# A change to a kernel

A Trainium2 kernel in Tile. Each change is traced through the code before it is run; then its result is given, and at the end why.

## The reference

~~~python
import numpy as np
import jax
import jax.numpy as jnp
def _softmax(x, axis=-1):
    return jax.nn.softmax(x, axis=axis)
def _gelu(x):
    return jax.nn.gelu(x, approximate=True)
def _silu(x):
    return jax.nn.silu(x)
def _sigmoid(x):
    return jax.nn.sigmoid(x)
def _layernorm(x, axis=-1, eps=1e-05):
    m = jnp.mean(x, axis=axis, keepdims=True)
    v = jnp.var(x, axis=axis, keepdims=True)
    return (x - m) / jnp.sqrt(v + eps)
def _scatter_add(tgt, idx, src, axis=0):
    return tgt.at[idx].add(src)
def _segment_sum(src, seg, n):
    return jax.ops.segment_sum(src, seg, n)
kernel_name = 'mk_seq_postln_d1_jaxref_r4_4009cc'
def setup_inputs(seed: int=0):
    np.random.seed(seed)
    _w = jnp.asarray
    def _L0_attn_setup():
        import jax, jax.numpy as jnp
        import numpy as np
        D_MODEL = 256
        NHEAD = 16
        HEAD_DIM = D_MODEL // NHEAD
        B, L = (4, 1024)
        LN_EPS = 1e-05
        def _retention(v, lam):
            def step(state, v_t):
                state = lam[None, :, None] * state + v_t
                return (state, state)
            v_l_first = jnp.swapaxes(v, 0, 1)
            init = jnp.zeros(v_l_first.shape[1:], dtype=v.dtype)
            _, states = jax.lax.scan(step, init, v_l_first)
            return jnp.swapaxes(states, 0, 1)
        key = jax.random.key(seed)
        ks = jax.random.split(key, 8)
        x = jax.random.normal(ks[0], (B, L, D_MODEL), dtype=jnp.float32)
        sin = jnp.zeros((L, HEAD_DIM), dtype=jnp.float32)
        cos = jnp.zeros((L, HEAD_DIM), dtype=jnp.float32)
        decay = jax.random.uniform(ks[1], (NHEAD, 2, 1), dtype=jnp.float32)
        scale = 0.02
        Wq = jax.random.normal(ks[2], (D_MODEL, D_MODEL), dtype=jnp.float32) * scale
        Wv = jax.random.normal(ks[3], (D_MODEL, D_MODEL), dtype=jnp.float32) * scale
        Wo = jax.random.normal(ks[4], (D_MODEL, D_MODEL), dtype=jnp.float32) * scale
        Wg = jax.random.normal(ks[5], (D_MODEL, D_MODEL), dtype=jnp.float32) * scale
        ln_g = jnp.ones((D_MODEL,), dtype=jnp.float32)
        ln_b = jnp.zeros((D_MODEL,), dtype=jnp.float32)
        return {'x': x, 'sin': sin, 'cos': cos, 'decay': decay, 'Wq': Wq, 'Wv': Wv, 'Wo': Wo, 'Wg': Wg, 'ln_g': ln_g, 'ln_b': ln_b}
    _L0_attn_in = _L0_attn_setup()
    def _L0_ffn_setup():
        import jax, jax.numpy as jnp
        import numpy as np
        TOP_K = 2
        N_EXPERTS = 8
        key = jax.random.key(seed)
        k_x, k_g, k_w1, k_w2 = jax.random.split(key, 4)
        B, S, d_in, d_hid, d_out, E = (8, 512, 256, 512, 256, N_EXPERTS)
        s_gate = float(np.sqrt(6.0 / (d_in + E)))
        s_w1 = float(np.sqrt(6.0 / (d_in + d_hid)))
        s_w2 = float(np.sqrt(6.0 / (d_hid + d_out)))
        x = jax.random.normal(k_x, (B, S, d_in), dtype=jnp.float32)
        gate_W = jax.random.uniform(k_g, (d_in, E), jnp.float32, -s_gate, s_gate)
        W1 = jax.random.uniform(k_w1, (E, d_in, d_hid), jnp.float32, -s_w1, s_w1)
        b1 = jnp.zeros((E, d_hid), jnp.float32)
        W2 = jax.random.uniform(k_w2, (E, d_hid, d_out), jnp.float32, -s_w2, s_w2)
        b2 = jnp.zeros((E, d_out), jnp.float32)
        return {'x': x, 'gate_W': gate_W, 'W1': W1, 'b1': b1, 'W2': W2, 'b2': b2}
    _L0_ffn_in = _L0_ffn_setup()
    _d = {'L0_attn_x': _L0_attn_in['x'], 'L0_attn_sin': _L0_attn_in['sin'], 'L0_attn_cos': _L0_attn_in['cos'], 'L0_attn_decay': _L0_attn_in['decay'], 'L0_attn_Wq': _L0_attn_in['Wq'], 'L0_attn_Wv': _L0_attn_in['Wv'], 'L0_attn_Wo': _L0_attn_in['Wo'], 'L0_attn_Wg': _L0_attn_in['Wg'], 'L0_attn_ln_g': _L0_attn_in['ln_g'], 'L0_attn_ln_b': _L0_attn_in['ln_b'], 'L0_ffn_gate_W': _L0_ffn_in['gate_W'], 'L0_ffn_W1': _L0_ffn_in['W1'], 'L0_ffn_b1': _L0_ffn_in['b1'], 'L0_ffn_W2': _L0_ffn_in['W2'], 'L0_ffn_b2': _L0_ffn_in['b2']}
    _x0 = _d['L0_attn_x']
    _d['L0_attn_x'] = jax.random.normal(jax.random.fold_in(jax.random.key(seed), 1), (2, 4096, 256), dtype=_x0.dtype)
    del _x0
    return _d
def reference(L0_attn_x, L0_attn_sin, L0_attn_cos, L0_attn_decay, L0_attn_Wq, L0_attn_Wv, L0_attn_Wo, L0_attn_Wg, L0_attn_ln_g, L0_attn_ln_b, L0_ffn_gate_W, L0_ffn_W1, L0_ffn_b1, L0_ffn_W2, L0_ffn_b2):
    def _L0_attn_ref(x, sin, cos, decay, Wq, Wv, Wo, Wg, ln_g, ln_b):
        import jax, jax.numpy as jnp
        import numpy as np
        D_MODEL = 256
        NHEAD = 16
        HEAD_DIM = D_MODEL // NHEAD
        B, L = (4, 1024)
        LN_EPS = 1e-05
        def _retention(v, lam):
            def step(state, v_t):
                state = lam[None, :, None] * state + v_t
                return (state, state)
            v_l_first = jnp.swapaxes(v, 0, 1)
            init = jnp.zeros(v_l_first.shape[1:], dtype=v.dtype)
            _, states = jax.lax.scan(step, init, v_l_first)
            return jnp.swapaxes(states, 0, 1)
        del sin, cos
        Bx, Lx, D = x.shape
        H = decay.shape[0]
        Dh = D // H
        q = (x @ Wq.T).reshape(Bx, Lx, H, Dh)
        v = (x @ Wv.T).reshape(Bx, Lx, H, Dh)
        lam = decay[:, 1, 0]
        state = _retention(v, lam)
        y = (q * state).reshape(Bx, Lx, D)
        mu = jnp.mean(y, axis=-1, keepdims=True)
        var = jnp.mean(jnp.square(y - mu), axis=-1, keepdims=True)
        y = (y - mu) * jax.lax.rsqrt(var + LN_EPS) * ln_g + ln_b
        gate = jax.nn.silu(x @ Wg.T)
        y = y * gate
        return y @ Wo.T
    def _L0_ffn_ref(x, gate_W, W1, b1, W2, b2):
        import jax, jax.numpy as jnp
        import numpy as np
        TOP_K = 2
        N_EXPERTS = 8
        E = W1.shape[0]
        d_in = x.shape[-1]
        d_out = W2.shape[-1]
        x_flat = x.reshape(-1, d_in)
        logits = x_flat @ gate_W
        gates = jax.nn.softmax(logits, axis=-1)
        tk_g, tk_i = jax.lax.top_k(gates, TOP_K)
        tk_g = tk_g / (jnp.sum(tk_g, axis=-1, keepdims=True) + 1e-08)
        cw = jnp.sum(jax.nn.one_hot(tk_i, E, dtype=x.dtype) * tk_g[..., None], axis=1)
        out = x_flat
        for e in range(E):
            h = jax.nn.relu(x_flat @ W1[e] + b1[e])
            out = out + cw[:, e:e + 1] * (h @ W2[e] + b2[e])
        return out.reshape(x.shape[:-1] + (d_out,))
    x = L0_attn_x
    x = _layernorm(x + _L0_attn_ref(x, L0_attn_sin, L0_attn_cos, L0_attn_decay, L0_attn_Wq, L0_attn_Wv, L0_attn_Wo, L0_attn_Wg, L0_attn_ln_g, L0_attn_ln_b), axis=-1)
    x = _layernorm(x + _L0_ffn_ref(x, L0_ffn_gate_W, L0_ffn_W1, L0_ffn_b1, L0_ffn_W2, L0_ffn_b2), axis=-1)
    return x
_drawn_inputs = setup_inputs
def setup_inputs(seed=0):
    import zlib
    import numpy as np
    out = dict(_drawn_inputs(seed))
    spreads = {'L0_attn_sin': (0.0, 0.1),
     'L0_attn_cos': (0.0, 0.1),
     'L0_attn_ln_g': (1.0, 0.6),
     'L0_attn_ln_b': (0.0, 0.57),
     'L0_ffn_b1': (0.0, 0.268),
     'L0_ffn_b2': (0.0, 0.1)}
    factors = {}
    for name, (base, spread) in spreads.items():
        noise = np.random.default_rng([zlib.crc32(name.encode()), seed]).standard_normal(out[name].shape)
        drawn = base * np.exp(spread * noise) if base else spread * noise
        out[name] = jnp.asarray(drawn.astype(out[name].dtype))
    for name, factor in factors.items():
        out[name] = (out[name] * factor).astype(out[name].dtype)
    return out
~~~

## The kernel

This version passes the check below.

~~~python
from contextlib import ExitStack
import concourse.bass as bass
import concourse.tile as tile
from concourse import mybir
from concourse.bass import ts
from concourse.masks import make_identity
from concourse._compat import with_exitstack
FP = mybir.dt.float32
AF = mybir.ActivationFunctionType
ALU = mybir.AluOpType
AX = mybir.AxisListType
P = 128
TB = 512
NT = TB // P
EPS = 1e-5
@with_exitstack
def kernel_body(
    ctx: ExitStack,
    tc: tile.TileContext,
    x: bass.AP,
    decay: bass.AP,
    wqT: bass.AP,
    wvT: bass.AP,
    wgT: bass.AP,
    woT: bass.AP,
    ln_g: bass.AP,
    ln_b: bass.AP,
    gate_w: bass.AP,
    w1: bass.AP,
    b1: bass.AP,
    w2: bass.AP,
    b2: bass.AP,
    out: bass.AP,
):
    nc = tc.nc
    B, L, D = x.shape
    H = decay.shape[0]
    E, _, F = w1.shape
    NC = D // P
    NF = F // P
    NB = B * L // TB
    BPS = L // TB
    DH = D // H
    xb = x.rearrange("b (n t p) d -> (b n) p t d", t=NT, p=P)
    ob = out.rearrange("b (n t p) d -> (b n) p t d", t=NT, p=P)
    const = ctx.enter_context(tc.tile_pool(name="const", bufs=1))
    work = ctx.enter_context(tc.tile_pool(name="work", bufs=2))
    small = ctx.enter_context(tc.tile_pool(name="small", bufs=2))
    ps_a = ctx.enter_context(tc.tile_pool(name="ps_a", bufs=3, space=bass.MemoryType.PSUM))
    ps_h = ctx.enter_context(tc.tile_pool(name="ps_h", bufs=3, space=bass.MemoryType.PSUM))
    ps_o = ctx.enter_context(tc.tile_pool(name="ps_o", bufs=2, space=bass.MemoryType.PSUM))
    x_tiles = {}
    def load_x(i):
        t = work.tile([P, NT, D], FP, tag="x", name=f"x_{i}", bufs=3)
        nc.sync.dma_start(out=t, in_=xb[i])
        x_tiles[i] = t
    load_x(0)
    def load_square(name, w):
        t = const.tile([P, NC, D], FP, tag=name, name=name)
        nc.sync.dma_start(out=t, in_=w.rearrange("(c p) o -> p c o", p=P))
        return t
    lam_row = const.tile([1, H], FP, tag="lam_row", name="lam_row")
    nc.scalar.dma_start(out=lam_row, in_=decay[:, 1, :].rearrange("h x -> x h"))
    wv_sb = load_square("wv_sb", wvT)
    wq_sb = load_square("wq_sb", wqT)
    wg_sb = load_square("wg_sb", wgT)
    wo_sb = load_square("wo_sb", woT)
    lng_sb = const.tile([P, NC], FP, tag="lng", name="lng_sb")
    nc.scalar.dma_start(out=lng_sb, in_=ln_g)
    lnb_sb = const.tile([P, NC], FP, tag="lnb", name="lnb_sb")
    nc.scalar.dma_start(out=lnb_sb, in_=ln_b)
    gw_sb = const.tile([P, NC, E], FP, tag="gw", name="gw_sb")
    nc.scalar.dma_start(out=gw_sb, in_=gate_w.rearrange("(c p) e -> p c e", p=P))
    b1_sb = const.tile([P, E * NF], FP, tag="b1", name="b1_sb")
    nc.scalar.dma_start(out=b1_sb, in_=b1)
    b2_sb = const.tile([E, D], FP, tag="b2", name="b2_sb")
    nc.scalar.dma_start(out=b2_sb, in_=b2)
    w1_sb, w2_sb = [], []
    for e in range(E):
        t = const.tile([P, NC, F], FP, tag=f"w1_{e}", name=f"w1_{e}")
        nc.scalar.dma_start(out=t, in_=w1[e].rearrange("(c p) f -> p c f", p=P))
        w1_sb.append(t)
        t = const.tile([P, NF, D], FP, tag=f"w2_{e}", name=f"w2_{e}")
        nc.scalar.dma_start(out=t, in_=w2[e].rearrange("(c p) d -> p c d", p=P))
        w2_sb.append(t)
    if NB > 1:
        load_x(1)
    ident = const.tile([P, P], FP, tag="ident", name="ident")
    make_identity(nc, ident)
    ones_d = const.tile([P, P], FP, tag="ones_d", name="ones_d")
    nc.vector.memset(ones_d, 1.0 / D)
    eps_sb = const.tile([P, 1], FP, tag="eps", name="eps_sb")
    nc.vector.memset(eps_sb, EPS)
    rank_sb = const.tile([P, NT, E], FP, tag="rank", name="rank_sb")
    for e in range(E):
        nc.vector.memset(rank_sb[:, :, e : e + 1], float(E - e))
    lam_ch = const.tile([1, H, DH], FP, tag="lam_ch", name="lam_ch")
    nc.vector.tensor_copy(lam_ch, lam_row.unsqueeze(2).broadcast_to([1, H, DH]))
    lam_flat = lam_ch.rearrange("x h d -> x (h d)")
    lam_ps = ps_a.tile([P, TB], FP, tag="pa", name="lam_ps")
    for c in range(NC):
        nc.tensor.transpose(lam_ps[:, c : c + 1], lam_flat[:, ts(c, P)], ident[:1, :1])
    lam_col = const.tile([P, NC], FP, tag="lam_col", name="lam_col")
    nc.vector.tensor_copy(lam_col, lam_ps[:, :NC])
    ones_t = const.tile([P, TB], FP, tag="ones_t", name="ones_t")
    nc.vector.memset(ones_t, 1.0)
    lam_sb = const.tile([P, NC, TB], FP, tag="lam", name="lam_sb")
    for c in range(NC):
        nc.vector.tensor_scalar_mul(lam_sb[:, c, :], ones_t, lam_col[:, c : c + 1])
    def rstd_of(var, name):
        n = var.shape[1]
        std = small.tile([P, n, 1], FP, tag="std", name=f"std_{name}")
        nc.scalar.activation(std, var, AF.Sqrt, bias=eps_sb)
        r = small.tile([P, n, 1], FP, tag="rstd", name=f"rstd_{name}")
        nc.vector.reciprocal(r, std)
        return r
    def layernorm_rows(src, dst, name):
        mv = small.tile([P, NT, 2], FP, tag="mv", name=f"mv_{name}")
        for t in range(NT):
            st = small.tile([P, 6], FP, tag="bnst", name=f"bnst_{name}_{t}", bufs=4)
            nc.vector.bn_stats(st, src[:, t, :])
            nc.vector.bn_aggr(mv[:, t, :], st)
        r = rstd_of(mv[:, :, 1:2], name)
        for t in range(NT):
            nc.vector.tensor_scalar(
                dst[:, t, :], src[:, t, :], mv[:, t, 0:1], r[:, t, :], ALU.subtract, ALU.mult
            )
    def columns_of(src, dst, name):
        for c in range(NC):
            pt = ps_a.tile([P, TB], FP, tag="pa", name=f"pt_{name}_{c}")
            for t in range(NT):
                nc.tensor.transpose(pt[:, ts(t, P)], src[:, t, ts(c, P)], ident)
            if c % 2 == 0:
                nc.vector.tensor_copy(dst[:, c, :], pt)
            else:
                nc.scalar.copy(dst[:, c, :], pt)
    def project(w, xT, o, name):
        ps = ps_a.tile([P, TB], FP, tag="pa", name=name)
        for c in range(NC):
            nc.tensor.matmul(
                ps, w[:, c, ts(o, P)], xT[:, c, :], start=(c == 0), stop=(c == NC - 1)
            )
        return ps
    def mean_over_channels(src, name):
        ps = ps_a.tile([P, TB], FP, tag="pa", name=name)
        for c in range(NC):
            nc.tensor.matmul(ps, ones_d, src[:, c, :], start=(c == 0), stop=(c == NC - 1))
        return ps
    states = {}
    routed = {}
    def attention(i):
        x_t = x_tiles.pop(i)
        xT = work.tile([P, NC, TB], FP, tag="xT", name=f"xT_{i}")
        columns_of(x_t, xT, f"x_{i}")
        yield
        state = work.tile([P, NC, TB], FP, tag="state", name=f"state_{i}")
        for o in range(NC):
            v_ps = project(wv_sb, xT, o, f"v_{i}_{o}")
            first = i % BPS == 0
            nc.vector.tensor_tensor_scan(
                state[:, o, :],
                lam_sb[:, o, :],
                v_ps,
                0.0 if first else states[i - 1][:, o, TB - 1 : TB],
                ALU.mult,
                ALU.add,
            )
        states[i] = state
        yield
        y = work.tile([P, NC, TB], FP, tag="y", name=f"y_{i}")
        for o in range(NC):
            q_ps = project(wq_sb, xT, o, f"q_{i}_{o}")
            nc.vector.tensor_tensor(y[:, o, :], q_ps, state[:, o, :], ALU.mult)
        yield
        gate = work.tile([P, NC, TB], FP, tag="gate", name=f"gate_{i}")
        for o in range(NC):
            g_ps = project(wg_sb, xT, o, f"g_{i}_{o}")
            nc.scalar.activation(gate[:, o, :], g_ps, AF.Sigmoid)
            nc.vector.tensor_tensor(gate[:, o, :], g_ps, gate[:, o, :], ALU.mult)
        yield
        mu_ps = mean_over_channels(y, f"mu_{i}")
        sq = work.tile([P, NC, TB], FP, tag="sq", name=f"sq_{i}", bufs=1)
        for c in range(NC):
            nc.vector.tensor_tensor(y[:, c, :], y[:, c, :], mu_ps, ALU.subtract)
            nc.gpsimd.tensor_tensor(sq[:, c, :], y[:, c, :], y[:, c, :], ALU.mult)
        yield
        var_ps = mean_over_channels(sq, f"var_{i}")
        rs = work.tile([P, TB], FP, tag="rs", name=f"rs_{i}", bufs=1)
        nc.scalar.activation(rs, var_ps, AF.Sqrt, bias=eps_sb)
        nc.vector.reciprocal(rs, rs)
        for c in range(NC):
            nc.vector.tensor_tensor(y[:, c, :], y[:, c, :], rs, ALU.mult)
            nc.vector.tensor_scalar(
                y[:, c, :], y[:, c, :], lng_sb[:, c : c + 1], lnb_sb[:, c : c + 1],
                ALU.mult, ALU.add,
            )
            nc.gpsimd.tensor_tensor(y[:, c, :], y[:, c, :], gate[:, c, :], ALU.mult)
        yield
        r = work.tile([P, NT, D], FP, tag="r", name=f"r_{i}", bufs=1)
        for t in range(NT):
            o_ps = ps_a.tile([P, TB], FP, tag="pa", name=f"ao_{i}_{t}")
            for c in range(NC):
                nc.tensor.matmul(
                    o_ps[:, :D], y[:, c, ts(t, P)], wo_sb[:, c, :],
                    start=(c == 0), stop=(c == NC - 1),
                )
            nc.vector.tensor_tensor(r[:, t, :], o_ps[:, :D], x_t[:, t, :], ALU.add)
        yield
        x1 = work.tile([P, NT, D], FP, tag="x1", name=f"x1_{i}")
        layernorm_rows(r, x1, f"a{i}")
        yield
        x1T = work.tile([P, NC, TB], FP, tag="x1T", name=f"x1T_{i}")
        columns_of(x1, x1T, f"x1_{i}")
        yield
        lg_ps = ps_a.tile([P, NT, E], FP, tag="pa", name=f"lg_{i}")
        for t in range(NT):
            for c in range(NC):
                nc.tensor.matmul(
                    lg_ps[:, t, :], x1T[:, c, ts(t, P)], gw_sb[:, c, :],
                    start=(c == 0), stop=(c == NC - 1),
                )
        def stat(name):
            return small.tile([P, NT, 1], FP, tag=name, name=f"{name}_{i}")
        def row(name):
            return small.tile([P, NT, E], FP, tag=name, name=f"{name}_{i}")
        def wide(s):
            return s.broadcast_to([P, NT, E])
        m = stat("m")
        nc.vector.tensor_reduce(m, lg_ps, AX.X, ALU.max)
        g = row("g")
        nc.vector.tensor_tensor(g, lg_ps, wide(m), ALU.subtract)
        nc.scalar.activation(g, g, AF.Exp)
        den = stat("den")
        nc.vector.tensor_reduce(den, g, AX.X, ALU.add)
        nc.vector.reciprocal(den, den)
        nc.vector.tensor_tensor(g, g, wide(den), ALU.mult)
        yield
        def largest(src, name):
            top = stat(f"top{name}")
            nc.vector.tensor_reduce(top, src, AX.X, ALU.max)
            eq = row(f"eq{name}")
            nc.vector.tensor_tensor(eq, src, wide(top), ALU.is_equal)
            nc.vector.tensor_tensor(eq, eq, rank_sb, ALU.mult)
            best = stat(f"best{name}")
            nc.vector.tensor_reduce(best, eq, AX.X, ALU.max)
            hot = row(f"hot{name}")
            nc.vector.tensor_tensor(hot, eq, wide(best), ALU.is_equal)
            return top, hot
        top1, hot1 = largest(g, "1")
        rest = row("rest")
        nc.vector.scalar_tensor_tensor(rest, hot1, -2.0, g, ALU.mult, ALU.add)
        top2, hot2 = largest(rest, "2")
        yield
        tot = stat("tot")
        nc.vector.tensor_tensor(tot, top1, top2, ALU.add)
        nc.vector.tensor_scalar_add(tot, tot, 1e-8)
        nc.vector.reciprocal(tot, tot)
        cw = row("cw")
        nc.vector.tensor_tensor(hot1, hot1, hot2, ALU.add)
        nc.vector.tensor_tensor(cw, g, hot1, ALU.mult)
        nc.vector.tensor_tensor(cw, cw, wide(tot), ALU.mult)
        ct_ps = ps_a.tile([E, TB], FP, tag="pa", name=f"ct_{i}")
        for t in range(NT):
            nc.tensor.transpose(ct_ps[:, ts(t, P)], cw[:, t, :], ident)
        cwT = small.tile([E, TB], FP, tag="cwT", name=f"cwT_{i}")
        nc.scalar.copy(cwT, ct_ps)
        yield
        acc = work.tile([P, NT, D], FP, tag="acc", name=f"acc_{i}")
        for t in range(NT):
            bb_ps = ps_a.tile([P, TB], FP, tag="pa", name=f"bb_{i}_{t}")
            nc.tensor.matmul(bb_ps[:, :D], cwT[:, ts(t, P)], b2_sb, start=True, stop=True)
            nc.vector.scalar_tensor_tensor(
                acc[:, t, :], x1[:, t, :], 2.0, bb_ps[:, :D], ALU.mult, ALU.add
            )
        routed[i] = (x1T, cw, acc)
    def expert_hidden(i, e, x1T):
        hT = work.tile([P, NF, TB], FP, tag="hT", name=f"hT_{i}_{e}")
        for f in range(NF):
            ph = ps_h.tile([P, TB], FP, tag="ph", name=f"ph_{i}_{e}_{f}")
            for c in range(NC):
                nc.tensor.matmul(
                    ph, w1_sb[e][:, c, ts(f, P)], x1T[:, c, :],
                    start=(c == 0), stop=(c == NC - 1),
                )
            k = e * NF + f
            nc.scalar.activation(hT[:, f, :], ph, AF.Relu, bias=b1_sb[:, k : k + 1])
        return hT
    def expert_out(i, e, hT, cw, acc):
        for t in range(NT):
            po = ps_o.tile([P, D], FP, tag="po", name=f"po_{i}_{e}_{t}")
            for f in range(NF):
                nc.tensor.matmul(
                    po, hT[:, f, ts(t, P)], w2_sb[e][:, f, :],
                    start=(f == 0), stop=(f == NF - 1),
                )
            nc.vector.scalar_tensor_tensor(
                acc[:, t, :], po, cw[:, t, e : e + 1], acc[:, t, :], ALU.mult, ALU.add
            )
        if e == E - 1:
            res = work.tile([P, NT, D], FP, tag="res", name=f"res_{i}")
            layernorm_rows(acc, res, f"f{i}")
            nc.sync.dma_start(out=ob[i], in_=res)
    for _ in attention(0):
        pass
    pending = None
    for i in range(NB):
        if i + 2 < NB:
            load_x(i + 2)
        ahead = attention(i + 1) if i + 1 < NB else iter(())
        x1T, cw, acc = routed.pop(i)
        for e in range(E):
            hT = expert_hidden(i, e, x1T)
            next(ahead, None)
            if pending is not None:
                expert_out(*pending)
            pending = (i, e, hT, cw, acc)
            next(ahead, None)
        for _ in ahead:
            pass
    expert_out(*pending)
def kernel(**inputs):
    import numpy as _np
    import concourse.bacc as _bacc
    import concourse.tile as _tile
    from concourse import mybir as _mybir
    from concourse.bass_utils import run_bass_kernel_spmd as _run
    a = {name[3:]: _np.asarray(v) for name, v in inputs.items()}
    def columns(v):
        return v.reshape(-1, P).T
    laid = {
        "x": a["attn_x"],
        "decay": a["attn_decay"],
        "wqT": a["attn_Wq"].T,
        "wvT": a["attn_Wv"].T,
        "wgT": a["attn_Wg"].T,
        "woT": a["attn_Wo"].T,
        "ln_g": columns(a["attn_ln_g"]),
        "ln_b": columns(a["attn_ln_b"]),
        "gate_w": a["ffn_gate_W"],
        "w1": a["ffn_W1"],
        "b1": columns(a["ffn_b1"]),
        "w2": a["ffn_W2"],
        "b2": a["ffn_b2"],
    }
    nc = _bacc.Bacc("TRN2", target_bir_lowering=False, num_devices=1)
    arrays, args = {}, []
    for name, v in laid.items():
        v = _np.ascontiguousarray(v)
        arrays[f"in_{name}_dram"] = v
        args.append(nc.dram_tensor(f"in_{name}_dram", v.shape, _mybir.dt.from_np(v.dtype), kind="ExternalInput").ap())
    args.append(nc.dram_tensor("out_0_dram", laid["x"].shape, _mybir.dt.float32, kind="ExternalOutput").ap())
    with _tile.TileContext(nc) as tc:
        kernel_body(tc, *args)
    r = _run(nc, [arrays], core_ids=[0])
    return r.results[0]["out_0_dram"]
~~~

## The check

Each version is built for the chip and then run in the instruction-level simulator with its race detector on. The run must end, and the outputs must be finite and agree with the reference within bounds. A version can fail by a data race, a semaphore race, a deadlock, NaN or inf, wrong values, a read of memory that it has not written, or a refusal by the build. The simulator fills memory that was never written with NaN and refuses most reads of bytes that still belong to an earlier tile. Tile gives a tile its slot at its first write; tiles of one tag take their slots in the order in which the code first writes them, while other ready work may be reordered; a deadlock over slots is found when the kernel is built.

## Change 1, to the kernel above

~~~diff
--- before.py
+++ after.py
@@ -2,17 +2,21 @@
 import concourse.bass as bass
 import concourse.tile as tile
 from concourse import mybir
-from concourse.bass import ts
+from concourse.bass import ds, ts
 from concourse.masks import make_identity
 from concourse._compat import with_exitstack
 FP = mybir.dt.float32
+I32 = mybir.dt.int32
 AF = mybir.ActivationFunctionType
 ALU = mybir.AluOpType
 AX = mybir.AxisListType
 P = 128
 TB = 512
 NT = TB // P
+SL = 256
+NS = SL // P
 EPS = 1e-5
+GROUPS = (12, 4)
 @with_exitstack
 def kernel_body(
     ctx: ExitStack,
@@ -41,11 +45,14 @@
     NB = B * L // TB
     BPS = L // TB
     DH = D // H
+    assert sum(GROUPS) == NB
     xb = x.rearrange("b (n t p) d -> (b n) p t d", t=NT, p=P)
     ob = out.rearrange("b (n t p) d -> (b n) p t d", t=NT, p=P)
     const = ctx.enter_context(tc.tile_pool(name="const", bufs=1))
     work = ctx.enter_context(tc.tile_pool(name="work", bufs=2))
     small = ctx.enter_context(tc.tile_pool(name="small", bufs=2))
+    slot = ctx.enter_context(tc.tile_pool(name="slot", bufs=2))
+    dram = ctx.enter_context(tc.tile_pool(name="dram", bufs=1, space=bass.MemoryType.DRAM))
     ps_a = ctx.enter_context(tc.tile_pool(name="ps_a", bufs=3, space=bass.MemoryType.PSUM))
     ps_h = ctx.enter_context(tc.tile_pool(name="ps_h", bufs=3, space=bass.MemoryType.PSUM))
     ps_o = ctx.enter_context(tc.tile_pool(name="ps_o", bufs=2, space=bass.MemoryType.PSUM))
@@ -54,46 +61,40 @@
         t = work.tile([P, NT, D], FP, tag="x", name=f"x_{i}", bufs=3)
         nc.sync.dma_start(out=t, in_=xb[i])
         x_tiles[i] = t
-    load_x(0)
     def load_square(name, w):
         t = const.tile([P, NC, D], FP, tag=name, name=name)
-        nc.sync.dma_start(out=t, in_=w.rearrange("(c p) o -> p c o", p=P))
+        nc.scalar.dma_start(out=t, in_=w.rearrange("(c p) o -> p c o", p=P))
         return t
+    load_x(0)
     lam_row = const.tile([1, H], FP, tag="lam_row", name="lam_row")
     nc.scalar.dma_start(out=lam_row, in_=decay[:, 1, :].rearrange("h x -> x h"))
     wv_sb = load_square("wv_sb", wvT)
     wq_sb = load_square("wq_sb", wqT)
     wg_sb = load_square("wg_sb", wgT)
-    wo_sb = load_square("wo_sb", woT)
     lng_sb = const.tile([P, NC], FP, tag="lng", name="lng_sb")
     nc.scalar.dma_start(out=lng_sb, in_=ln_g)
     lnb_sb = const.tile([P, NC], FP, tag="lnb", name="lnb_sb")
     nc.scalar.dma_start(out=lnb_sb, in_=ln_b)
+    load_x(1)
+    wo_sb = load_square("wo_sb", woT)
     gw_sb = const.tile([P, NC, E], FP, tag="gw", name="gw_sb")
     nc.scalar.dma_start(out=gw_sb, in_=gate_w.rearrange("(c p) e -> p c e", p=P))
-    b1_sb = const.tile([P, E * NF], FP, tag="b1", name="b1_sb")
-    nc.scalar.dma_start(out=b1_sb, in_=b1)
-    b2_sb = const.tile([E, D], FP, tag="b2", name="b2_sb")
-    nc.scalar.dma_start(out=b2_sb, in_=b2)
-    w1_sb, w2_sb = [], []
-    for e in range(E):
-        t = const.tile([P, NC, F], FP, tag=f"w1_{e}", name=f"w1_{e}")
-        nc.scalar.dma_start(out=t, in_=w1[e].rearrange("(c p) f -> p c f", p=P))
-        w1_sb.append(t)
-        t = const.tile([P, NF, D], FP, tag=f"w2_{e}", name=f"w2_{e}")
-        nc.scalar.dma_start(out=t, in_=w2[e].rearrange("(c p) d -> p c d", p=P))
-        w2_sb.append(t)
-    if NB > 1:
-        load_x(1)
     ident = const.tile([P, P], FP, tag="ident", name="ident")
     make_identity(nc, ident)
-    ones_d = const.tile([P, P], FP, tag="ones_d", name="ones_d")
-    nc.vector.memset(ones_d, 1.0 / D)
-    eps_sb = const.tile([P, 1], FP, tag="eps", name="eps_sb")
-    nc.vector.memset(eps_sb, EPS)
+    ones = const.tile([P, P], FP, tag="ones", name="ones")
+    nc.vector.memset(ones, 1.0)
+    tri = const.tile([P, P], FP, tag="tri", name="tri")
+    nc.gpsimd.affine_select(
+        out=tri, in_=ones, compare_op=ALU.is_gt, fill=0.0, base=0,
+        pattern=[[1, P]], channel_multiplier=-1,
+    )
+    half_neg = const.tile([P, NT, 1], FP, tag="half_neg", name="half_neg")
+    nc.vector.memset(half_neg, -0.5)
     rank_sb = const.tile([P, NT, E], FP, tag="rank", name="rank_sb")
     for e in range(E):
         nc.vector.memset(rank_sb[:, :, e : e + 1], float(E - e))
+    nc.vector.tensor_scalar_mul(lng_sb, lng_sb, 0.5)
+    nc.vector.tensor_scalar_mul(lnb_sb, lnb_sb, 0.5)
     lam_ch = const.tile([1, H, DH], FP, tag="lam_ch", name="lam_ch")
     nc.vector.tensor_copy(lam_ch, lam_row.unsqueeze(2).broadcast_to([1, H, DH]))
     lam_flat = lam_ch.rearrange("x h d -> x (h d)")
@@ -107,33 +108,62 @@
     lam_sb = const.tile([P, NC, TB], FP, tag="lam", name="lam_sb")
     for c in range(NC):
         nc.vector.tensor_scalar_mul(lam_sb[:, c, :], ones_t, lam_col[:, c : c + 1])
-    def rstd_of(var, name):
+    MAXS = 4 + 14
+    m_tab = const.tile([1, MAXS, E], FP, tag="m_tab", name="m_tab")
+    nc.gpsimd.iota(m_tab, [[1, MAXS], [0, E]], base=0, channel_multiplier=0,
+                   allow_small_or_imprecise_dtypes=True)
+    e_tab = const.tile([1, MAXS, E], FP, tag="e_tab", name="e_tab")
+    nc.gpsimd.iota(e_tab, [[0, MAXS], [1, E]], base=0, channel_multiplier=0,
+                   allow_small_or_imprecise_dtypes=True)
+    zeros = const.tile([P, NS, D], FP, tag="zeros", name="zeros")
+    nc.gpsimd.memset(zeros, 0.0)
+    class Group:
+        def __init__(self, k, n_blocks):
+            self.k, self.n_blocks = k, n_blocks
+            self.cap = n_blocks * TB + SL
+            self.dump = E * self.cap
+            rows = self.dump + SL
+            self.xs = dram.tile([rows, D], FP, tag=f"xs_{k}", name=f"xs_{k}")
+            self.ys = dram.tile([rows, D], FP, tag=f"ys_{k}", name=f"ys_{k}")
+            self.put_zeros(self.dump)
+            self.first = const.tile([P, E], FP, tag=f"first_{k}", name=f"first_{k}")
+            nc.gpsimd.iota(self.first, [[self.cap, E]], base=0, channel_multiplier=0,
+                           allow_small_or_imprecise_dtypes=True)
+            self.base = self.first
+            self.taken = const.tile([1, E], FP, tag=f"taken_{k}", name=f"taken_{k}")
+            nc.vector.memset(self.taken, 0.0)
+            self.off = const.tile([1, MAXS, E], FP, tag=f"off_{k}", name=f"off_{k}")
+            nc.vector.tensor_scalar(
+                self.off, m_tab, float(SL), float(-self.dump), ALU.mult, ALU.add
+            )
+        def put_zeros(self, row):
+            nc.sync.dma_start(
+                out=self.xs[ds(row, SL), :].rearrange("(t p) d -> p t d", p=P), in_=zeros
+            )
+    groups = [Group(k, n) for k, n in enumerate(GROUPS)]
+    place = {}
+    for gr in groups:
+        for j in range(gr.n_blocks):
+            place[len(place)] = (gr, j)
+    def rstd_of(var, name, eps=EPS):
         n = var.shape[1]
-        std = small.tile([P, n, 1], FP, tag="std", name=f"std_{name}")
-        nc.scalar.activation(std, var, AF.Sqrt, bias=eps_sb)
         r = small.tile([P, n, 1], FP, tag="rstd", name=f"rstd_{name}")
-        nc.vector.reciprocal(r, std)
+        nc.gpsimd.tensor_scalar(r, var, eps, 1.0, ALU.add, ALU.mult)
+        nc.gpsimd.tensor_tensor(r, r, half_neg[:, :n, :], ALU.pow)
         return r
-    def layernorm_rows(src, dst, name):
+    def row_stats(src, name):
         mv = small.tile([P, NT, 2], FP, tag="mv", name=f"mv_{name}")
         for t in range(NT):
             st = small.tile([P, 6], FP, tag="bnst", name=f"bnst_{name}_{t}", bufs=4)
-            nc.vector.bn_stats(st, src[:, t, :])
+            nc.vector.bn_stats(st, src(t))
             nc.vector.bn_aggr(mv[:, t, :], st)
-        r = rstd_of(mv[:, :, 1:2], name)
-        for t in range(NT):
-            nc.vector.tensor_scalar(
-                dst[:, t, :], src[:, t, :], mv[:, t, 0:1], r[:, t, :], ALU.subtract, ALU.mult
-            )
+        return mv
     def columns_of(src, dst, name):
         for c in range(NC):
             pt = ps_a.tile([P, TB], FP, tag="pa", name=f"pt_{name}_{c}")
             for t in range(NT):
                 nc.tensor.transpose(pt[:, ts(t, P)], src[:, t, ts(c, P)], ident)
-            if c % 2 == 0:
-                nc.vector.tensor_copy(dst[:, c, :], pt)
-            else:
-                nc.scalar.copy(dst[:, c, :], pt)
+            nc.scalar.copy(dst[:, c, :], pt)
     def project(w, xT, o, name):
         ps = ps_a.tile([P, TB], FP, tag="pa", name=name)
         for c in range(NC):
@@ -141,13 +171,9 @@
                 ps, w[:, c, ts(o, P)], xT[:, c, :], start=(c == 0), stop=(c == NC - 1)
             )
         return ps
-    def mean_over_channels(src, name):
-        ps = ps_a.tile([P, TB], FP, tag="pa", name=name)
-        for c in range(NC):
-            nc.tensor.matmul(ps, ones_d, src[:, c, :], start=(c == 0), stop=(c == NC - 1))
-        return ps
     states = {}
-    routed = {}
+    x1s, poss, wts = {}, {}, {}
+    slots = []
     def attention(i):
         x_t = x_tiles.pop(i)
         xT = work.tile([P, NC, TB], FP, tag="xT", name=f"xT_{i}")
@@ -167,7 +193,7 @@
             )
         states[i] = state
         yield
-        y = work.tile([P, NC, TB], FP, tag="y", name=f"y_{i}")
+        y = work.tile([P, NC, TB], FP, tag="y", name=f"y_{i}", bufs=1)
         for o in range(NC):
             q_ps = project(wq_sb, xT, o, f"q_{i}_{o}")
             nc.vector.tensor_tensor(y[:, o, :], q_ps, state[:, o, :], ALU.mult)
@@ -175,41 +201,63 @@
         gate = work.tile([P, NC, TB], FP, tag="gate", name=f"gate_{i}")
         for o in range(NC):
             g_ps = project(wg_sb, xT, o, f"g_{i}_{o}")
-            nc.scalar.activation(gate[:, o, :], g_ps, AF.Sigmoid)
-            nc.vector.tensor_tensor(gate[:, o, :], g_ps, gate[:, o, :], ALU.mult)
-        yield
-        mu_ps = mean_over_channels(y, f"mu_{i}")
-        sq = work.tile([P, NC, TB], FP, tag="sq", name=f"sq_{i}", bufs=1)
+            nc.scalar.activation(gate[:, o, :], g_ps, AF.Tanh, scale=0.5)
+            nc.vector.scalar_tensor_tensor(
+                gate[:, o, :], gate[:, o, :], 1.0, g_ps, ALU.add, ALU.mult
+            )
+        yield
+        yn = work.tile([P, NT, D], FP, tag="yn", name=f"yn_{i}", bufs=1)
+        yt = []
+        for t2 in range(NT // 2):
+            pt = ps_a.tile([P, 2, D], FP, tag="pa", name=f"yt_{i}_{t2}")
+            for u in range(2):
+                for c in range(NC):
+                    nc.tensor.transpose(
+                        pt[:, u, ts(c, P)], y[:, c, ts(2 * t2 + u, P)], ident
+                    )
+            yt.append(pt)
+        mv = row_stats(lambda t: yt[t // 2][:, t % 2, :], f"y{i}")
+        r = rstd_of(mv[:, :, 1:2], f"y{i}")
+        for t in range(NT):
+            nc.vector.tensor_scalar(
+                yn[:, t, :], yt[t // 2][:, t % 2, :], mv[:, t, 0:1], r[:, t, :],
+                ALU.subtract, ALU.mult,
+            )
+        yield
+        yg = work.tile([P, NC, TB], FP, tag="yg", name=f"yg_{i}", bufs=1)
         for c in range(NC):
-            nc.vector.tensor_tensor(y[:, c, :], y[:, c, :], mu_ps, ALU.subtract)
-            nc.gpsimd.tensor_tensor(sq[:, c, :], y[:, c, :], y[:, c, :], ALU.mult)
-        yield
-        var_ps = mean_over_channels(sq, f"var_{i}")
-        rs = work.tile([P, TB], FP, tag="rs", name=f"rs_{i}", bufs=1)
-        nc.scalar.activation(rs, var_ps, AF.Sqrt, bias=eps_sb)
-        nc.vector.reciprocal(rs, rs)
-        for c in range(NC):
-            nc.vector.tensor_tensor(y[:, c, :], y[:, c, :], rs, ALU.mult)
+            pt = ps_a.tile([P, TB], FP, tag="pa", name=f"yc_{i}_{c}")
+            for t in range(NT):
+                nc.tensor.transpose(pt[:, ts(t, P)], yn[:, t, ts(c, P)], ident)
+            nc.scalar.activation(
+                yg[:, c, :], pt, AF.Identity,
+                bias=lnb_sb[:, c : c + 1], scale=lng_sb[:, c : c + 1],
+            )
+            nc.gpsimd.tensor_tensor(yg[:, c, :], yg[:, c, :], gate[:, c, :], ALU.mult)
+        yield
+        rr = work.tile([P, NT, D], FP, tag="rr", name=f"rr_{i}", bufs=1)
+        for t2 in range(NT // 2):
+            o_ps = ps_a.tile([P, 2, D], FP, tag="pa", name=f"ao_{i}_{t2}")
+            for u in range(2):
+                for c in range(NC):
+                    nc.tensor.matmul(
+                        o_ps[:, u, :], yg[:, c, ts(2 * t2 + u, P)], wo_sb[:, c, :],
+                        start=(c == 0), stop=(c == NC - 1),
+                    )
+            nc.vector.tensor_tensor(
+                rr[:, 2 * t2 : 2 * t2 + 2, :], o_ps, x_t[:, 2 * t2 : 2 * t2 + 2, :], ALU.add
+            )
+        yield
+        x1 = work.tile([P, NT, D], FP, tag="x1", name=f"x1_{i}", bufs=NB)
+        mv = row_stats(lambda t: rr[:, t, :], f"a{i}")
+        r = rstd_of(mv[:, :, 1:2], f"a{i}")
+        for t in range(NT):
             nc.vector.tensor_scalar(
-                y[:, c, :], y[:, c, :], lng_sb[:, c : c + 1], lnb_sb[:, c : c + 1],
-                ALU.mult, ALU.add,
-            )
-            nc.gpsimd.tensor_tensor(y[:, c, :], y[:, c, :], gate[:, c, :], ALU.mult)
-        yield
-        r = work.tile([P, NT, D], FP, tag="r", name=f"r_{i}", bufs=1)
-        for t in range(NT):
-            o_ps = ps_a.tile([P, TB], FP, tag="pa", name=f"ao_{i}_{t}")
-            for c in range(NC):
-                nc.tensor.matmul(
-                    o_ps[:, :D], y[:, c, ts(t, P)], wo_sb[:, c, :],
-                    start=(c == 0), stop=(c == NC - 1),
-                )
-            nc.vector.tensor_tensor(r[:, t, :], o_ps[:, :D], x_t[:, t, :], ALU.add)
-        yield
-        x1 = work.tile([P, NT, D], FP, tag="x1", name=f"x1_{i}")
-        layernorm_rows(r, x1, f"a{i}")
-        yield
-        x1T = work.tile([P, NC, TB], FP, tag="x1T", name=f"x1T_{i}")
+                x1[:, t, :], rr[:, t, :], mv[:, t, 0:1], r[:, t, :], ALU.subtract, ALU.mult
+            )
+        x1s[i] = x1
+        yield
+        x1T = work.tile([P, NC, TB], FP, tag="x1T", name=f"x1T_{i}", bufs=1)
         columns_of(x1, x1T, f"x1_{i}")
         yield
         lg_ps = ps_a.tile([P, NT, E], FP, tag="pa", name=f"lg_{i}")
@@ -235,7 +283,7 @@
         nc.vector.reciprocal(den, den)
         nc.vector.tensor_tensor(g, g, wide(den), ALU.mult)
         yield
-        def largest(src, name):
+        def largest(src, name, hot):
             top = stat(f"top{name}")
             nc.vector.tensor_reduce(top, src, AX.X, ALU.max)
             eq = row(f"eq{name}")
@@ -243,81 +291,246 @@
             nc.vector.tensor_tensor(eq, eq, rank_sb, ALU.mult)
             best = stat(f"best{name}")
             nc.vector.tensor_reduce(best, eq, AX.X, ALU.max)
-            hot = row(f"hot{name}")
             nc.vector.tensor_tensor(hot, eq, wide(best), ALU.is_equal)
-            return top, hot
-        top1, hot1 = largest(g, "1")
+            return top
+        hot = small.tile([P, 2, NT, E], FP, tag="hot", name=f"hot_{i}")
+        top1 = largest(g, "1", hot[:, 0])
         rest = row("rest")
-        nc.vector.scalar_tensor_tensor(rest, hot1, -2.0, g, ALU.mult, ALU.add)
-        top2, hot2 = largest(rest, "2")
+        nc.vector.scalar_tensor_tensor(rest, hot[:, 0], -2.0, g, ALU.mult, ALU.add)
+        top2 = largest(rest, "2", hot[:, 1])
         yield
         tot = stat("tot")
         nc.vector.tensor_tensor(tot, top1, top2, ALU.add)
-        nc.vector.tensor_scalar_add(tot, tot, 1e-8)
+        nc.vector.tensor_scalar(tot, tot, 1e-8, 2.0, ALU.add, ALU.mult)
         nc.vector.reciprocal(tot, tot)
-        cw = row("cw")
-        nc.vector.tensor_tensor(hot1, hot1, hot2, ALU.add)
-        nc.vector.tensor_tensor(cw, g, hot1, ALU.mult)
-        nc.vector.tensor_tensor(cw, cw, wide(tot), ALU.mult)
-        ct_ps = ps_a.tile([E, TB], FP, tag="pa", name=f"ct_{i}")
-        for t in range(NT):
-            nc.tensor.transpose(ct_ps[:, ts(t, P)], cw[:, t, :], ident)
-        cwT = small.tile([E, TB], FP, tag="cwT", name=f"cwT_{i}")
-        nc.scalar.copy(cwT, ct_ps)
-        yield
-        acc = work.tile([P, NT, D], FP, tag="acc", name=f"acc_{i}")
-        for t in range(NT):
-            bb_ps = ps_a.tile([P, TB], FP, tag="pa", name=f"bb_{i}_{t}")
-            nc.tensor.matmul(bb_ps[:, :D], cwT[:, ts(t, P)], b2_sb, start=True, stop=True)
-            nc.vector.scalar_tensor_tensor(
-                acc[:, t, :], x1[:, t, :], 2.0, bb_ps[:, :D], ALU.mult, ALU.add
-            )
-        routed[i] = (x1T, cw, acc)
-    def expert_hidden(i, e, x1T):
-        hT = work.tile([P, NF, TB], FP, tag="hT", name=f"hT_{i}_{e}")
-        for f in range(NF):
-            ph = ps_h.tile([P, TB], FP, tag="ph", name=f"ph_{i}_{e}_{f}")
-            for c in range(NC):
-                nc.tensor.matmul(
-                    ph, w1_sb[e][:, c, ts(f, P)], x1T[:, c, :],
-                    start=(c == 0), stop=(c == NC - 1),
-                )
-            k = e * NF + f
-            nc.scalar.activation(hT[:, f, :], ph, AF.Relu, bias=b1_sb[:, k : k + 1])
-        return hT
-    def expert_out(i, e, hT, cw, acc):
-        for t in range(NT):
-            po = ps_o.tile([P, D], FP, tag="po", name=f"po_{i}_{e}_{t}")
+        wt = small.tile([P, 2, NT, 1], FP, tag="wt", name=f"wt_{i}", bufs=NB)
+        nc.vector.tensor_tensor(wt[:, 0], top1, tot, ALU.mult)
+        nc.vector.tensor_tensor(wt[:, 1], top2, tot, ALU.mult)
+        wts[i] = wt
+        gr, j = place[i]
+        taken = row("took")
+        nc.vector.tensor_tensor(taken, hot[:, 0], hot[:, 1], ALU.add)
+        upto = small.tile([P, NT + 1, E], FP, tag="upto", name=f"upto_{i}")
+        nc.vector.memset(upto[:, 0, :], 0.0)
+        for t in range(NT):
+            nc.vector.tensor_tensor(upto[:, t + 1, :], upto[:, t, :], taken[:, t, :], ALU.add)
+        n_ps = ps_a.tile([P, NT + 1, E], FP, tag="pa", name=f"n_{i}")
+        nc.tensor.matmul(n_ps, ones, upto, start=True, stop=False)
+        nc.tensor.matmul(n_ps[:, :NT, :], tri, taken, start=False, stop=True)
+        at = row("at")
+        nc.vector.tensor_tensor(
+            at, n_ps[:, :NT, :], gr.base.unsqueeze(1).broadcast_to([P, NT, E]), ALU.add
+        )
+        base = small.tile([P, E], FP, tag=f"base", name=f"base_{i}")
+        nc.vector.tensor_tensor(base, n_ps[:, NT, :], gr.base, ALU.add)
+        gr.base = base
+        nc.vector.tensor_tensor(
+            hot, hot, at.unsqueeze(1).broadcast_to([P, 2, NT, E]), ALU.mult
+        )
+        pos = small.tile([P, 2, NT, 1], I32, tag="pos", name=f"pos_{i}", bufs=NB)
+        with nc.allow_low_precision(reason="row numbers are whole and below 2 ** 24"):
+            for k in range(2):
+                nc.vector.tensor_reduce(pos[:, k], hot[:, k], AX.X, ALU.add)
+        poss[i] = pos
+        for t in range(NT):
+            for k in range(2):
+                nc.gpsimd.indirect_dma_start(
+                    out=gr.xs,
+                    out_offset=bass.IndirectOffsetOnAxis(ap=pos[:, k, t, :], axis=0),
+                    in_=x1s[i][:, t, :],
+                    in_offset=None,
+                )
+        yield
+        schedule(gr, j)
+    def schedule(gr, j):
+        last = j == gr.n_blocks - 1
+        before = max(0, 4 * j - 7)
+        n = 4 * gr.n_blocks + 7 - before if last else max(0, 4 * (j + 1) - 7) - before
+        if n == 0:
+            return
+        name = f"{gr.k}_{j}"
+        def vec(tag, dtype=FP):
+            return small.tile([1, E], dtype, tag=f"s_{tag}", name=f"{tag}_{name}")
+        def tab(tag):
+            return small.tile([1, MAXS, E], FP, tag=f"s_{tag}", name=f"{tag}_{name}")[:, :n, :]
+        def wide(v):
+            return v.unsqueeze(1).broadcast_to([1, n, E])
+        if last:
+            ends = vec("ends", I32)
+            nc.vector.tensor_copy(ends, gr.base[:1, :])
+            for e in range(E):
+                gr.put_zeros(
+                    nc.values_load(
+                        ends[:, e : e + 1], engines=[mybir.EngineType.SP],
+                        min_val=e * gr.cap, max_val=(e + 1) * gr.cap - SL,
+                    )
+                )
+        rows = vec("rows", I32)
+        nc.vector.scalar_tensor_tensor(
+            rows, gr.base[:1, :], float(SL - 1 if last else 0), gr.first[:1, :],
+            ALU.add, ALU.subtract,
+        )
+        full = vec("full", I32)
+        nc.vector.tensor_single_scalar(full, rows, SL.bit_length() - 1, ALU.logical_shift_right)
+        free = vec("free")
+        nc.vector.tensor_tensor(free, full, gr.taken, ALU.subtract)
+        upto = vec("upto")
+        nc.vector.tensor_tensor_scan(upto, ones[:1, :E], free, 0.0, ALU.mult, ALU.add)
+        below = vec("below")
+        nc.vector.tensor_tensor(below, upto, free, ALU.subtract)
+        got = tab("got")
+        nc.vector.tensor_tensor(got, wide(below), m_tab[:, :n, :], ALU.is_le)
+        past = tab("past")
+        nc.vector.tensor_tensor(past, wide(upto), m_tab[:, :n, :], ALU.is_le)
+        nc.vector.tensor_tensor(got, got, past, ALU.subtract)
+        row = vec("row")
+        nc.vector.tensor_tensor(row, gr.taken, below, ALU.subtract)
+        nc.vector.scalar_tensor_tensor(
+            row, row, float(SL), gr.first[:1, :], ALU.mult, ALU.add
+        )
+        if not last:
+            took = vec("take")
+            nc.vector.tensor_reduce(took, got.rearrange("x m e -> x e m"), AX.X, ALU.add)
+            nc.vector.tensor_tensor(gr.taken, gr.taken, took, ALU.add)
+        nc.vector.tensor_tensor(past, wide(row), gr.off[:, :n, :], ALU.add)
+        nc.vector.tensor_tensor(past, past, got, ALU.mult)
+        at = small.tile([1, MAXS, 1], FP, tag="s_at", name=f"at_{name}")[:, :n, :]
+        nc.vector.tensor_reduce(at, past, AX.X, ALU.add)
+        plan = small.tile([1, 2, MAXS, 1], I32, tag="s_plan", name=f"plan_{name}")
+        nc.vector.tensor_scalar_add(plan[:, 0, :n, :], at, float(gr.dump))
+        nc.vector.tensor_tensor(got, got, e_tab[:, :n, :], ALU.mult)
+        with nc.allow_low_precision(reason="expert numbers"):
+            nc.vector.tensor_reduce(plan[:, 1, :n, :], got, AX.X, ALU.add)
+        for m in range(n):
+            slots.append((gr, f"{name}_{m}", plan, m))
+    def load_slot(s):
+        gr, name, plan, m = s
+        row = nc.values_load(
+            plan[0:1, 0, m, :], engines=[mybir.EngineType.SP],
+            min_val=0, max_val=gr.dump,
+        )
+        e = nc.values_load(
+            plan[0:1, 1, m, :], engines=[mybir.EngineType.SP], min_val=0, max_val=E - 1
+        )
+        w1_t = slot.tile([P, NC, F], FP, tag="w1", name=f"w1_{name}")
+        nc.sync.dma_start(
+            out=w1_t, in_=w1[ds(e, 1)].rearrange("o (c p) f -> p (o c) f", p=P)
+        )
+        xg = slot.tile([P, NS, D], FP, tag="xg", name=f"xg_{name}")
+        nc.sync.dma_start(out=xg, in_=gr.xs[ds(row, SL), :].rearrange("(t p) d -> p t d", p=P))
+        b1_t = slot.tile([P, NF], FP, tag="b1", name=f"b1_{name}")
+        nc.sync.dma_start(out=b1_t, in_=b1[:, ds(e * NF, NF)])
+        w2_t = slot.tile([P, NF, D], FP, tag="w2", name=f"w2_{name}")
+        nc.sync.dma_start(
+            out=w2_t, in_=w2[ds(e, 1)].rearrange("o (c p) d -> p (o c) d", p=P)
+        )
+        b2_t = slot.tile([P, 1, D], FP, tag="b2", name=f"b2_{name}")
+        nc.sync.dma_start(out=b2_t, in_=b2[ds(e, 1)].partition_broadcast(P))
+        return gr, name, row, xg, w1_t, b1_t, w2_t, b2_t
+    def slot_hidden(s):
+        gr, name, row, xg, w1_t, b1_t, w2_t, b2_t = s
+        xgT = slot.tile([P, NC, SL], FP, tag="xgT", name=f"xgT_{name}")
+        pt = ps_h.tile([P, NC, SL], FP, tag="ph", name=f"xt_{name}")
+        for c in range(NC):
+            for t in range(NS):
+                nc.tensor.transpose(pt[:, c, ts(t, P)], xg[:, t, ts(c, P)], ident)
+        nc.vector.tensor_copy(xgT, pt)
+        hT = slot.tile([P, NF, SL], FP, tag="hT", name=f"hT_{name}")
+        for f2 in range(NF // 2):
+            ph = ps_h.tile([P, 2, SL], FP, tag="ph", name=f"ph_{name}_{f2}")
+            for u in range(2):
+                f = 2 * f2 + u
+                for c in range(NC):
+                    nc.tensor.matmul(
+                        ph[:, u, :], w1_t[:, c, ts(f, P)], xgT[:, c, :],
+                        start=(c == 0), stop=(c == NC - 1),
+                    )
+                nc.scalar.activation(
+                    hT[:, f, :], ph[:, u, :], AF.Relu, bias=b1_t[:, f : f + 1]
+                )
+        return gr, name, row, hT, w2_t, b2_t
+    def slot_out(s):
+        gr, name, row, hT, w2_t, b2_t = s
+        y = slot.tile([P, NS, D], FP, tag="ysl", name=f"ysl_{name}")
+        po = ps_o.tile([P, NS, D], FP, tag="po", name=f"po_{name}")
+        for t in range(NS):
             for f in range(NF):
                 nc.tensor.matmul(
-                    po, hT[:, f, ts(t, P)], w2_sb[e][:, f, :],
+                    po[:, t, :], hT[:, f, ts(t, P)], w2_t[:, f, :],
                     start=(f == 0), stop=(f == NF - 1),
                 )
-            nc.vector.scalar_tensor_tensor(
-                acc[:, t, :], po, cw[:, t, e : e + 1], acc[:, t, :], ALU.mult, ALU.add
-            )
-        if e == E - 1:
-            res = work.tile([P, NT, D], FP, tag="res", name=f"res_{i}")
-            layernorm_rows(acc, res, f"f{i}")
-            nc.sync.dma_start(out=ob[i], in_=res)
-    for _ in attention(0):
-        pass
-    pending = None
+        nc.vector.tensor_tensor(y, po, b2_t.broadcast_to([P, NS, D]), ALU.add)
+        nc.sync.dma_start(out=gr.ys[ds(row, SL), :].rearrange("(t p) d -> p t d", p=P), in_=y)
+    def combine(i):
+        gr, _ = place[i]
+        x1, pos, wt = x1s[i], poss[i], wts[i]
+        acc = work.tile([P, NT, D], FP, tag="acc", name=f"acc_{i}", bufs=1)
+        for t in range(NT):
+            for k in range(2):
+                yk = work.tile([P, D], FP, tag=f"y{k}", name=f"y{k}_{i}_{t}", bufs=3)
+                nc.gpsimd.indirect_dma_start(
+                    out=yk.bitcast(I32),
+                    out_offset=None,
+                    in_=gr.ys.bitcast(I32),
+                    in_offset=bass.IndirectOffsetOnAxis(ap=pos[:, k, t, :], axis=0),
+                )
+                nc.vector.scalar_tensor_tensor(
+                    acc[:, t, :], yk, wt[:, k, t, :], (x1 if k == 0 else acc)[:, t, :],
+                    ALU.mult, ALU.add,
+                )
+            yield
+        mv = row_stats(lambda t: acc[:, t, :], f"f{i}")
+        r = rstd_of(mv[:, :, 1:2], f"f{i}", EPS / 4)
+        for t in range(NT):
+            nc.vector.tensor_scalar(
+                x1[:, t, :], acc[:, t, :], mv[:, t, 0:1], r[:, t, :], ALU.subtract, ALU.mult
+            )
+        nc.sync.dma_start(out=ob[i], in_=x1)
+        yield
+    ready = []
+    hidden = []
+    left = {gr.k: 4 * gr.n_blocks + 7 for gr in groups}
+    def slot_steps():
+        if slots:
+            s = load_slot(slots.pop(0))
+            hidden.append(slot_hidden(s))
+            yield
+        if len(hidden) == 2 or (hidden and not slots):
+            s = hidden.pop(0)
+            slot_out(s)
+            gr = s[0]
+            left[gr.k] -= 1
+            if left[gr.k] == 0:
+                ready.extend(combine(i) for i in place if place[i][0] is gr)
+            yield
+    def some_combining(n):
+        for _ in range(n):
+            while ready:
+                if next(ready[0], "end") is None:
+                    break
+                ready.pop(0)
     for i in range(NB):
         if i + 2 < NB:
             load_x(i + 2)
-        ahead = attention(i + 1) if i + 1 < NB else iter(())
-        x1T, cw, acc = routed.pop(i)
-        for e in range(E):
-            hT = expert_hidden(i, e, x1T)
-            next(ahead, None)
-            if pending is not None:
-                expert_out(*pending)
-            pending = (i, e, hT, cw, acc)
-            next(ahead, None)
-        for _ in ahead:
+        n_slots = min(len(slots), 6)
+        n_steps = 13
+        done = 0
+        for step, _ in enumerate(attention(i)):
+            while done < (step + 1) * n_slots // n_steps:
+                for _ in slot_steps():
+                    pass
+                done += 1
+                some_combining(4)
+        while done < n_slots:
+            for _ in slot_steps():
+                pass
+            done += 1
+            some_combining(4)
+    while slots or hidden:
+        for _ in slot_steps():
             pass
-    expert_out(*pending)
+        some_combining(6)
+    some_combining(1000)
 def kernel(**inputs):
     import numpy as _np
     import concourse.bacc as _bacc
~~~

### Trace

1. Hunks in diff order.
   - Header: adds `ds`, `I32`, `SL = 256`, `NS = 2`, `GROUPS = (12, 4)`, plus pools `slot` (2 buffers) and `dram`.
   - Loads: resident expert weights go; square weights move to the scalar queue.
   - Constants: `ones`, `tri`, `half_neg`, `m_tab`, `e_tab`, `zeros`; `lng_sb` and `lnb_sb` are halved.
   - `Group`: DRAM tiles `xs`, `ys`; counters `base`, `taken`; table `off`.
   - `rstd_of`: Pool add and pow. `row_stats` replaces `layernorm_rows`; `columns_of` copies on ScalarE.
   - `attention`: tanh gate, row-wise norm through transposes, `x1` with 16 buffers, routing positions, scatter.
   - New `schedule`, `load_slot`, `slot_hidden`, `slot_out`, `combine`, and driver loop.

2. Space. In `work`: x 12, xT 8, state 8, y 4, gate 8, yn 4, yg 4, rr 4, x1 64, x1T 4, acc 4, y0/y1 6, or 130 KiB. In `slot`: w1 8, xg 4, w2 8, b2 2, xgT 4, hT 8, ysl 4, about 38 KiB. Constants come to about 21 KiB and `small` to several. Near 196 KiB against the roughly 208 usable stated by the Trainium skill's SBUF page, so it fits. PSUM takes 3 + 3 + 2 = 8 banks; `yt` holds two of the three `pa` tiles, and no third is requested before they are read.

3. Algebra. Silu is `g*(1+tanh(g/2))/2`; the code forms `(tanh+1)*g` and the halved affine parameters supply the 1/2. The last norm sees `x1 + wt*y` with `wt = top/(2(sum+1e-8))`, exactly half the reference sum, and uses `EPS / 4`, which matches a quarter variance. `b2` is added before weighting, as in the reference.

4. Positions. `affine_select` keeps `i - p > 0`, so `tri[p,i]` counts earlier rows p < i. `upto[:, t]` sums earlier tiles, and `ones` totals it over partitions. The first matmul starts over all 40 columns; the second, `start=False`, covers 32 of them whose bits the first set, so it adds. Column NT holds the block total and feeds `base`. Rows stay below 2^24, hence exact. `hot` is one-hot, with a positive rank as `best`, so `pos` is one row number.

5. Slot counts. Can a non-last schedule ask for more full slots than exist? After j+1 blocks there are 1024(j+1) rows; up to 255 may be left in each of 8 experts, so full slots number at least 4(j+1) - 7. That is the cumulative request. For group 0: j=0 gives 0, j=1 gives 1, j=2..10 give 4 each, j=11 gives 55 - 37 = 18, equal to `MAXS`. Sum 1 + 36 + 18 = 55 = `left`. Group 1: 0, 1, 4, 18, sum 23. Both match.

6. Slot rows. For expert e, m with `below <= m < upto` yields `(taken - below + m)*256 + first`. Unused m gives 0 + dump with expert 0. The last schedule rounds up by `SL - 1`, and `put_zeros` first writes 256 rows from `ends`, so the partial slot reads data then zeros. An expert's capacity is n*512 + 256, so those zeros stay in its region. The dump region was zeroed in `Group`. The gather reads only rows that some slot wrote.

7. Is `plan` overwritten before its slots are loaded? It has two buffers. `attention` yields 12 times and `n_steps` is 13, so during the generator at most `12*n_slots//13` are done; the remainder follow `schedule`. At i=2: one slot, loaded after `plan_0_2` is written; two plans are live, which fits. At i=3: `plan_0_3` takes the buffer of `plan_0_1`, already read. At i=11 18 slots are added; i=12 uses 6; i=13 uses 6 and adds one; i=14 begins with 7 and uses 6, five inside the generator.

8. So at i=14 `plan_1_2` wants the buffer of `plan_0_11`, while the m=17 load of `plan_0_11` stands later in the code. Is this a cycle? The first write of `plan_1_2` waits for that `values_load`. The load needs only `plan_0_11` and the SP work before it: earlier slot loads and outputs, none depending on `plan_1_2`. Its priority is lower, but it is ready work, which may be moved ahead of the blocked write. The release therefore arrives. This inversion is a risk only if loads could not be moved. At i=15 `plan_1_3` takes `plan_1_1`, whose only slot is first of five and loaded within the generator.

9. Slot tiles. `load_slot` s1 and its hidden part precede `slot_out` s0; then s0 frees before s2 loads. Two buffers of w2, b2 and hT suffice. `hidden` is flushed when `slots` empties. `acc` has one buffer, and `some_combining` drains one generator at a time; three `y0`/`y1` buffers are consumed in order.

10. DRAM ordering. Scatters into `xs`, runtime-row reads of `xs`, writes to `ys` and gathers from `ys` all go through tiles of `dram`, for which Tile records RAW, WAR and WAW. The DMA page of the Trainium skill says queue order gives no completion order, so these tracked waits are what carry it. Repeated dump writes to `ys` are WAW on one tile. Scatter indices are distinct within one DMA, since one k gives each row its own position.

11. PSUM sharing. `ph[:, 0]` is read by ScalarE while `ph[:, 1]` lies in the same bank; Tile serialises same-bank pairs of two engines within one tile. Starting group u=1 clears bits only after group u=0 is finished, and data survive. `po`, `o_ps` and `lg_ps` run their groups in sequence likewise.

12. Operands. Pool ops use SBUF only: `var` is from `mv`, `yg` and `gate` are SBUF. The two-tensor VectorE ops have at most one PSUM input. Whether Pool tensor-tensor takes `ALU.pow` the Trainium skill does not say. Integer reductions sit under `allow_low_precision`. Float reads of `full` convert. Both the scatter and gather use a [128, 1] int32 index and matching dtypes, so Pool DMA has no cast.

13. In-place final norm: `x1` of block i is written in `combine` after its scatters and residual reads, ordered as WAR; the 16 buffers never recycle.

14. Weighing: no wrong value, unwritten row or space fault follows. The riskiest access is the late m=17 read of `plan_0_11` against the first write of `plan_1_2`; it is closed because `plan[0:1, 0, m, :]` for that slot depends on nothing blocked. Some doubt stays with builder rules on pow and runtime registers. The forecast is a pass.

Verdict before the run: it passes the check (chance of passing: 77 in 100).

### Result

The version passed the check. It also gave the right result on a Trainium2 chip.

## Why change 1 passed

A near version produced NaN or inf:

~~~text
NonfiniteError: xs_0_136 has 2560 nan elements, 3.90625%
~~~

From that version to this one:

~~~diff
--- before.py
+++ after.py
@@ -116,12 +116,15 @@
     nc.gpsimd.iota(e_tab, [[0, MAXS], [1, E]], base=0, channel_multiplier=0,
                    allow_small_or_imprecise_dtypes=True)
+    zeros = const.tile([P, NS, D], FP, tag="zeros", name="zeros")
+    nc.gpsimd.memset(zeros, 0.0)
     class Group:
         def __init__(self, k, n_blocks):
             self.k, self.n_blocks = k, n_blocks
-            self.cap = n_blocks * TB
+            self.cap = n_blocks * TB + SL
             self.dump = E * self.cap
             rows = self.dump + SL
             self.xs = dram.tile([rows, D], FP, tag=f"xs_{k}", name=f"xs_{k}")
             self.ys = dram.tile([rows, D], FP, tag=f"ys_{k}", name=f"ys_{k}")
+            self.put_zeros(self.dump)
             self.first = const.tile([P, E], FP, tag=f"first_{k}", name=f"first_{k}")
             nc.gpsimd.iota(self.first, [[self.cap, E]], base=0, channel_multiplier=0,
@@ -133,4 +136,8 @@
             nc.vector.tensor_scalar(
                 self.off, m_tab, float(SL), float(-self.dump), ALU.mult, ALU.add
+            )
+        def put_zeros(self, row):
+            nc.sync.dma_start(
+                out=self.xs[ds(row, SL), :].rearrange("(t p) d -> p t d", p=P), in_=zeros
             )
     groups = [Group(k, n) for k, n in enumerate(GROUPS)]
@@ -349,4 +356,14 @@
         def wide(v):
             return v.unsqueeze(1).broadcast_to([1, n, E])
+        if last:
+            ends = vec("ends", I32)
+            nc.vector.tensor_copy(ends, gr.base[:1, :])
+            for e in range(E):
+                gr.put_zeros(
+                    nc.values_load(
+                        ends[:, e : e + 1], engines=[mybir.EngineType.SP],
+                        min_val=e * gr.cap, max_val=(e + 1) * gr.cap - SL,
+                    )
+                )
         rows = vec("rows", I32)
         nc.vector.scalar_tensor_tensor(
@@ -453,7 +470,7 @@
                 yk = work.tile([P, D], FP, tag=f"y{k}", name=f"y{k}_{i}_{t}", bufs=3)
                 nc.gpsimd.indirect_dma_start(
-                    out=yk,
+                    out=yk.bitcast(I32),
                     out_offset=None,
-                    in_=gr.ys,
+                    in_=gr.ys.bitcast(I32),
                     in_offset=bass.IndirectOffsetOnAxis(ap=pos[:, k, t, :], axis=0),
                 )
~~~

The easiest place to break is a part-filled slot. The last `schedule` rounds up with `float(SL - 1 if last else 0)`, and `load_slot` then reads a fixed `gr.xs[ds(row, SL), :]`, 256 rows, although the scatters wrote only as many as the router chose. The rule comes from the checker: never-written memory is NaN.

The near version had no zero fill. Its message fits such a read: 2560 is 3.90625% of 65536, which is 256 rows of 256 channels, and the scatters write whole rows, so ten unwritten tail rows in group 0. An unwritten dump slot would have been wholly NaN, so this was not the dump read.

Here `if last:` copies `gr.base` to `ends`, and `gr.put_zeros(...)` writes 256 rows from each expert's end before the slots are loaded. `self.cap = n_blocks * TB + SL` keeps that write inside the expert's region even if every token chose it. `self.put_zeros(self.dump)` covers the unused slots that read row `dump`. Earlier schedules use only full slots: they ask for 4(j+1) - 7 in all, and at least that many exist, so they read scattered rows only. The diff also views the gather from `ys` as `I32`; the message names `xs`, so that line does not bear on this fault. Tile tracks the zero writes, scatters and reads through the tile `xs`.

The trace in hindsight. The forecast was right. Step 6 decided it: the partial slot "reads data then zeros", the capacity holds the extra rows, and the dump region is zeroed. The recounts hold: 55 and 23 slots, 130 and 38 KiB, eight banks, 12 yields, five of six slots inside the generator at i=14. Step 8 rested on a guess that the builder would move the m=17 read ahead of the blocked `plan_1_2` write; the successful build shows that no slot deadlock arises. Step 12 left `ALU.pow` on Pool open; the build, the simulator and the chip run settle that it is accepted and gives right results here. The doubt about runtime registers closes the same way.

To carry over. When a change packs rows by a runtime count and then reads fixed-size chunks, check who writes the tail of each last chunk and of any dummy chunk before the read, and that the padding write stays within its region.
